# A change to a kernel

A Trainium2 kernel in raw Bass. Each change is traced through the code before it is run; then its result is given, and at the end why.

## The inputs

From the reference program:

~~~python
kernel_name = 'mk_adj_resnorm_d4_adj_512_6e130a'
~~~

The reference program's inputs, by name, type and shape:

~~~text
x: float32 [128, 64, 512]
adj: int32 [64, 64]
L0_gnn_W: float32 [512, 1024]
L0_gnn_b: float32 [512]
L1_gnn_W_heads: float32 [4, 512, 512]
L1_gnn_a_heads: float32 [4, 1024]
L1_gnn_W_out: float32 [2048, 512]
L1_gnn_a_out: float32 [1024]
L1_gnn_w1: float32 [512, 512]
L1_gnn_b1: float32 [512]
L1_gnn_w2: float32 [512, 512]
L1_gnn_b2: float32 [512]
L1_gnn_ln_gamma: float32 [512]
L1_gnn_ln_beta: float32 [512]
L2_gnn_W: float32 [512, 512]
L2_gnn_a_src: float32 [512]
L2_gnn_a_dst: float32 [512]
L3_gnn_W: float32 [512, 512]
L3_gnn_a_src: float32 [512]
L3_gnn_a_dst: float32 [512]
~~~

## The kernel

This version passes the check below. Parts that the changes do not touch are left out, as marked.

~~~python
from contextlib import ExitStack
import concourse.bass as bass
from concourse import mybir
F32 = mybir.dt.float32
F32R = mybir.dt.float32r
I32 = mybir.dt.int32
ALU = mybir.AluOpType
ACT = mybir.ActivationFunctionType
AX_X = mybir.AxisListType.X
P = 128
D = 512
KC = D // P
NODES = 64
HEADS = 4
# ... lines 15 to 19 left out
def ge(eng, sem, value):
    if not isinstance(value, int) or value > 0:
        eng.wait_ge(sem, value)
def capped(n, most):
    return min(n, most) if isinstance(n, int) else n
# ... lines 25 to 34 left out
class Attention:
# ... lines 36 to 118 left out
    def act_turned(self, nc, act, t):
        act.wait_ge(self.turned_done, t + 1)
        if isinstance(t, int) and t == 0:
            act.wait_ge(self.zeroed, 1)
        for g in range(2):
            r = slice(g * NODES, (g + 1) * NODES)
            nc.scalar.copy(self.turned[r, :, r], self.turned_psum[r, :, r]).then_inc(self.turned_ready, 1)
class HeadAttention:
# ... lines 127 to 202 left out
    def act_turned(self, nc, act, t, p, j, agg_done):
        act.wait_ge(self.turned_done, t + 1)
        ge(act, agg_done, 4 * (p - 1) + 2 + j + 1)
        for g in range(2):
            r = slice(g * NODES, (g + 1) * NODES)
            nc.scalar.copy(self.turned[r, j, :, :], self.turned_psum[r, :, r]).then_inc(self.turned_ready, 1)
# ... lines 209 to 248 left out
class SlotAttention:
# ... lines 250 to 277 left out
    def act_turned(self, nc, act, t):
        act.wait_ge(self.turned_done, t + 1)
        if isinstance(t, int) and t == 0:
            act.wait_ge(self.zeroed, 1)
        for g in range(2):
            r = slice(g * NODES, (g + 1) * NODES)
            nc.scalar.copy(self.turned[r, :, r], self.turned_psum[r, :, r]).then_inc(self.turned_ready, 1)
# ... lines 285 to 317 left out
def gnn_stack_kernel(nc, x, x_turned, adj, W0T, b0, Wh, ah, Wo, ao, w1, b1, w2, b2, gamma, beta,
                     W2, a2s, a2d, W3, a3s, a3d, out):
    B, N, _ = x.shape
    T = B * N // P
# ... lines 322 to 324 left out
    att_rows = nc.dram_tensor("att_scratch", (T * P, D), F32).ap()
    att_hi_rows = nc.dram_tensor("att_hi_scratch", (T * P, D), F32).ap()
    att_lo_rows = nc.dram_tensor("att_lo_scratch", (T * P, D), F32).ap()
# ... lines 328 to 331 left out
    with ExitStack() as top:
# ... lines 333 to 350 left out
        w_first_loaded = sem("w_first_loaded")
        x1_out = [sem(f"x1_out{b}") for b in range(2)]
        NV = 2 * HEADS
# ... lines 354 to 358 left out
        att_stored = sem("att_stored")
        stage_loaded = sem("stage_loaded")
        with ExitStack() as ctx:
# ... lines 362 to 370 left out
            stage = sb("stage", [P, D])
# ... lines 372 to 393 left out
            early_f = early_turn[:, 0, 0:NV]
# ... lines 395 to 420 left out
            def count(t, r):
                return 16 * (t // XR) + 16 if isinstance(t, int) else 8 * (t - r) + 16
            def turned_rows(t):
                return x_turned[bass.ts(t, P), :].rearrange("p (c n) -> p c n", n=P)
            def groups(eng, step, early={}):
                def group(G, vectors):
                    for r in range(GROUP):
                        step(G * GROUP + r, r, G * KC + r // 2 if vectors else None, G)
                        if isinstance(G, int) and G * GROUP + r in early:
# ... lines 430 to 436 left out
                for G in range(HEADS + 2, T // GROUP):
                    group(G, False)
            @block.sync
            def _(sp):
# ... lines 441 to 455 left out
                def step(t, r, q, G):
                    late = isinstance(G, int) and G >= HEADS
# ... lines 458 to 467 left out
                    if not isinstance(t, int) or t + 3 < T:
# ... lines 469 to 471 left out
                    if not isinstance(t, int) or t + XR < T:
# ... lines 473 to 482 left out
            def _(pool):
# ... lines 484 to 505 left out
                def load_block(q, source, k):
                    ge(pool, big_lo_ready, q)
                    pool.dma_start(stage[:], source[bass.ts(k, P), :]).then_inc(stage_loaded, 16)
                def split_hi(q):
                    pool.wait_ge(stage_loaded, 16 * q + 16)
                    nc.gpsimd.tensor_copy(big_hi[:, bass.ds(q, 1), :], stage[:, None, :]
                                          ).then_inc(big_hi_ready, 1)
                def split_lo(q):
                    pool.wait_ge(big_hi_ready, q + 1)
                    nc.gpsimd.tensor_tensor(big_lo[:, bass.ds(q, 1), :], stage[:, None, :],
# ... lines 516 to 531 left out
                def two(t, r, q, source, k):
                    load_block(q, source, k)
                    tile(t, r)
                    if not isinstance(t, int) or t > 0:
# ... lines 536 to 540 left out
                def rstd(t):
                    norm.pool_rstd(nc, pool, t, x1_ready, norm_consts)
                    if isinstance(t, int):
# ... lines 544 to 555 left out
                rstd(T - 1)
            @block.scalar
            def _(act):
                for k in range(2 * KC // WP):
                    first = (k * WP + KC) % (2 * KC)
                    if k == 0:
                        act.wait_ge(turned_loaded[0], 16)
                        nc.scalar.copy(xT[0][0][:], xf[0][:]).then_inc(xT_hi_ready, 1)
                    act.wait_ge(w0_loaded[k % 2], 16 * (k // 2 + 1))
                    nc.scalar.copy(w0[0][:, first:first + WP, :], w0f[k % 2]).then_inc(w0_hi_ready, 1)
                def x_hi(t, b):
                    act.wait_ge(turned_loaded[b], count(t, b))
                    ge(act, wi_done, t - 1)
                    nc.scalar.copy(xT[b][0][:], xf[b][:]).then_inc(xT_hi_ready, 1)
                def step(t, b, more=True):
# ... lines 571 to 574 left out
                    nc.scalar.copy(wj[0][:], wj_psum[:]).then_inc(wj_hi_ready, 1)
                def normalise(t, b):
                    act.wait_ge(norm.shift_ready, t + 1)
                    ge(act, x1_out[b], 16 * (t // 2) if isinstance(t, int) else 8 * (t - b))
# ... lines 579 to 585 left out
                with act.Fori(1, T // 2 - 8) as g:
# ... lines 587 to 590 left out
                def keep_early(i):
# ... lines 592 to 594 left out
                    nc.scalar.copy(early_xT, early_turn[:]).then_inc(early_kept, 1)
                for t in range(T - 16, T):
                    step(t, t % 2, t < T - 1)
# ... lines 598 to 602 left out
                    if t == 58:
                        at.act_turned(nc, act, 0, 0, 0, None)
                        at.act_exp(nc, act, 1)
                    if t == 61:
                        at.act_turned(nc, act, 1, 0, 1, None)
                normalise(T - 1, 1)
            @block.vector
            def _(dve):
# ... lines 611 to 663 left out
                def step(t, r, q, G):
                    b = r % 2
                    if not isinstance(t, int) or t + 1 < T:
# ... lines 667 to 684 left out
                    if isinstance(t, int):
# ... lines 686 to 697 left out
                def pairs(q, r):
                    return 32 * (q // KC + 1) if isinstance(q, int) else 8 * (q - r // 2) + 32
                groups(dve, step)
            @block.tensor
            def _(pe):
                def products(t, r):
# ... lines 704 to 707 left out
                    for part in range(2):
                        if isinstance(t, int) and t == 0:
# ... lines 710 to 714 left out
                    for part in range(2):
                        if isinstance(t, int) and t == 0:
# ... lines 717 to 730 left out
                with pe.Fori(1, T // UN - 4) as g:
                    for r in range(UN):
                        products(g * UN + r, r)
                def turn_early(i):
                    pe.wait_ge(early_loaded, 16 * i + 16)
                    if i > 0:
                        pe.wait_ge(at.f_ready[(i - 1) % 2], NV * ((i - 1) // 2 + 1))
# ... lines 738 to 747 left out
                for t in range(T - 16, T):
# ... lines 749 to 761 left out
        with ExitStack() as ctx:
# ... lines 763 to 769 left out
            PAIRS = T // 2
            EARLY = 4
# ... lines 772 to 783 left out
            v_row = sb("v_row", [P, NV, D])
# ... lines 785 to 796 left out
            a_loaded, v_diag_ready, v_spread, v_ready, terms_ready = (
                sem("a_loaded"), sem("v_diag_ready"), sem("v_spread"), sem("v_ready"), sem("terms_ready"))
# ... lines 799 to 804 left out
            wo_done, who_ready, fo_part, uo_done, exo_ready, nego_ready, att_ready = (
                sem("wo_done"), sem("who_ready"), sem("fo_part"), sem("uo_done"), sem("exo_ready"),
                sem("nego_ready"), sem("att_ready"))
            cols_loaded, att_hi_made, att_lo_made, att_b2_made, att_hi_stored, att_lo_stored = (
                sem("cols_loaded"), sem("att_hi_made"), sem("att_lo_made"), sem("att_b2_made"),
                sem("att_hi_stored"), sem("att_lo_stored"))
# ... lines 811 to 815 left out
            w_hi = late("w_hi", [P, 4 * KC, D], F32R)
            attS = [(late("att_hi0", [P, KC, 2 * P], F32R), late("att_lo0", [P, KC, 2 * P], F32R))]
            stage = [w_first, late("w_second", [P, KC, D])]
# ... lines 819 to 845 left out
            class Gat:
                def __init__(self, name, q, agg, small, sums, own, at, rows, terms, aggS, z):
# ... lines 848 to 856 left out
                    self.diag_v_ready, self.v_spread, self.v_ready, self.terms_ready = (
                        sem(name + "_diag_v_ready"), sem(name + "_v_spread"), sem(name + "_v_ready"),
                        sem(name + "_terms_ready"))
            g2 = Gat("g2", 2 * KC, agg_2, small_2, wop[0], g2_own, 128, g2_rows, g2_terms, g2_agg, g2_z)
            g3 = Gat("g3", 3 * KC, agg_3, small_3, wop[1], g3_own, 256, g3_rows, g3_terms, g3_agg, g3_z)
            g2.wide, g3.wide = wop, (wop[1], shared)
            weights = (w1, w2, W2, W3)
            w_loaded = [sem(f"w_loaded{b}") for b in range(2)]
            w_hi_parts, w_lo_parts, rows_loaded = sem("w_hi_parts"), sem("w_lo_parts"), sem("rows_loaded")
# ... lines 866 to 875 left out
            def run(eng, step, first=-2):
                for p in range(first, 2):
                    step(p)
                with eng.Fori(2, PAIRS - 2) as p:
                    step(p)
                for p in range(PAIRS - 2, PAIRS):
                    step(p)
            def pair(p):
                return not isinstance(p, int) or 0 <= p < PAIRS
            def fresh(p):
                return not isinstance(p, int) or 0 < p < PAIRS
            def later(p):
                return not isinstance(p, int) or p > 0
            def by_head(bank):
                return bank.rearrange("p (h c n) -> p h c n", h=2, c=KC)
            def run3(eng, step, ahead=1):
                stop = T // R - ahead
# ... lines 893 to 898 left out
                for n in range(stop * R, T + 6):
                    step(n, n % R)
            def live(n, lag):
                return not isinstance(n, int) or 0 <= n - lag < T
            def loads(t, r):
                return 16 * (t // 2 + 1) if isinstance(t, int) else 8 * (t - r % 2) + 16
            def pair_loads(i, r):
                return 64 * (i // 4 + 1) if isinstance(i, int) else 16 * (i - r % 4) + 64
# ... lines 907 to 912 left out
            def _(sp):
                for j in range(2):
                    sp.dma_start(xa[j][:], rows(x1_rows, j)).then_inc(xa_loaded[j], 16)
                for b in range(2):
                    sp.wait_ge(x1_out[b], 16 * PAIRS)
                sp.dma_start(xd[:], rows(x1_rows, EARLY)).then_inc(xd_loaded, 16)
# ... lines 919 to 922 left out
                def load_dots(t):
                    sp.wait_ge(terms_ready, NV * (t - EARLY))
# ... lines 925 to 928 left out
                def store_halves(s, j):
                    sp.wait_ge(att_hi_made, s + 1)
                    sp.dma_start(rows(att_hi_rows, s), att_hi[:].bitcast(F32)).then_inc(att_hi_stored, 16)
                    sp.wait_ge(att_lo_made, s + 1)
                    sp.dma_start(rows(att_lo_rows, s), who[j][:]).then_inc(att_lo_stored, 16)
                def store(s, j):
                    store_halves(s, j)
                    store_natural(s)
                def store_natural(s):
                    sp.wait_ge(att_b2_made, s + 1)
                    sp.dma_start(rows(att_rows, s), attT[:]).then_inc(att_stored, 16)
                def step(p):
                    if pair(p - 2):
                        store(2 * p - 3, 1)
# ... lines 943 to 947 left out
                    if isinstance(p, int) and p == PAIRS - 1:
                        sp.wait_ge(at.prob_ready, T)
                        sp.dma_start(w_first[:], chunked(w1)).then_inc(w_first_loaded, 16)
                    if pair(p - 1):
                        store(2 * p - 2, 0)
# ... lines 953 to 965 left out
                def load_weights(k):
                    sp.dma_start(stage[k % 2][:], chunked(weights[k])).then_inc(w_loaded[k % 2], 16)
                def step3(n, r):
                    if live(n, 6):
                        sp.wait_ge(g3.x_ready, n - 5)
                        sp.dma_start(rows(out_rows, n - 6), res[:]).then_inc(res_stored, 16)
                    if live(n, 0) and live(n, -2):
                        sp.wait_ge(att_turned, n + 1)
                        load_natural(n + 2, r % 2)
                        if r % 2 == 1 and live(n, -6):
                            sp.wait_ge(h1_done, n + 3)
                            load_split(n + 5, (r // 2 + 1) % 2)
                        sp.wait_ge(x1b_ready, n + 1)
                        load_x1(n + 2, r % 2)
                m = PAIRS - 1
                sp.wait_ge(wo_done, 8 * m + 2)
                sp.wait_ge(att_hi_stored, 64)
                sp.wait_ge(att_lo_stored, 64)
                sp.wait_ge(att_stored, 32)
                load_split(0, 0)
                load_natural(0, 0)
                sp.wait_ge(agg_done, 4 * PAIRS)
                sp.dma_start(gamma_row[:], gamma.partition_broadcast(P)).then_inc(rows_loaded, 16)
                sp.wait_ge(terms_ready, NV * (T - EARLY))
                sp.dma_start(beta_row[:], beta.partition_broadcast(P)).then_inc(rows_loaded, 16)
# ... lines 991 to 994 left out
                sp.wait_ge(wo_done, 8 * PAIRS)
                load_split(2, 1)
                store_natural(2 * m - 1)
                load_natural(1, 1)
                load_x1(1, 1)
                sp.wait_ge(w_lo_parts, KC)
                load_weights(2)
                sp.wait_ge(h1_done, 2)
                load_split(4, 0)
                step3(0, 0)
                store(2 * m, 0)
                sp.wait_ge(w_lo_parts, 2 * KC)
                load_weights(3)
                step3(1, 1)
                store(2 * m + 1, 1)
                sp.wait_ge(att_hi_stored, 16 * T)
                sp.wait_ge(att_lo_stored, 16 * T)
                sp.wait_ge(att_stored, 16 * T)
                run3(sp, step3, ahead=2)
                sp.wait_ge(res_stored, 16 * T)
            @block.gpsimd
            def _(pool):
                nc.gpsimd.sem_clear(layer0_sems)
                ao_.pool_zero(nc)
                def products_of(t, p, j, ks):
                    for k in ks:
                        if isinstance(t, int) and t == EARLY:
                            pool.wait_ge(v_ready, k + 1)
                        if k == ks[0]:
                            pool.wait_ge(xd_loaded, 16 * (t - EARLY + 1))
                        if k >= TR:
                            ge(pool, at.f_ready[j], NV * p + k - TR + 1)
                        elif not isinstance(t, int) or t > EARLY:
                            ge(pool, at.f_ready[1 - j], NV * (p - 1 + j) + NV + k - TR + 1)
                        nc.gpsimd.tensor_tensor(terms[:, k % TR, :], xd[:], v_row[:, k, :], ALU.mult
                                                ).then_inc(terms_ready, 1)
                def split_att(s, j):
                    pool.wait_ge(att_hi_made, s + 1)
                    nc.gpsimd.tensor_tensor(who[j][:].bitcast(F32R), attT[:], att_hi[:].bitcast(F32), ALU.subtract
                                            ).then_inc(att_lo_made, 1)
                    if isinstance(s, int) and s == 0:
                        pool.wait_ge(cols_loaded, 32)
                    pool.wait_ge(att_lo_made, s + 1)
                    nc.gpsimd.tensor_tensor(attT[:].rearrange("p (c n) -> p c n", c=KC),
                                            attT[:].rearrange("p (c n) -> p c n", c=KC),
                                            b2_col[:, :, None].to_broadcast([P, KC, P]), ALU.add
                                            ).then_inc(att_b2_made, 1)
                def step(p):
# ... lines 1043 to 1049 left out
                    if pair(p - 2):
                        split_att(2 * (p - 2) + 1, 1)
# ... lines 1052 to 1059 left out
                    if pair(p + 1):
                        if later(p):
                            products_of(2 * p + 3, p + 1, 1, range(7, NV))
# ... lines 1063 to 1078 left out
                    if fresh(p + 2):
                        products_of(2 * p + 4, p + 2, 0, range(6, NV))
                    if pair(m):
                        split_att(2 * m, 0)
# ... lines 1083 to 1086 left out
                def products3(g, t, k, x, ready):
                    if isinstance(t, int) and t == 0:
# ... lines 1089 to 1091 left out
                    nc.gpsimd.tensor_tensor(g.terms[:, k, :], x, g.v_row[:, k, :], ALU.mult
                                            ).then_inc(g.terms_ready, 1)
# ... lines 1094 to 1099 left out
                def shift_x1(n, r):
                    pool.wait_ge(x1_loaded[r % 2], loads(n, r))
                    ge(pool, z1_ready, n)
                    nc.gpsimd.tensor_tensor(x1b[:], x1[r % 2][:], beta_row[:], ALU.add).then_inc(x1b_ready, 1)
                def step3(n, r):
# ... lines 1105 to 1112 left out
                    if live(n, 0):
                        shift_x1(n, r)
                    if live(n, 3):
                        g2.norm.pool_rstd(nc, pool, n - 3, g2.x_ready, norm_consts)
                    if live(n, 1):
                        for k in range(2):
                            products3(g2, n - 1, k, x2[(r - 1) % R][:], x2_ready)
                        diag3(g2, n - 1)
                    if live(n, 3):
                        for k in range(2):
                            products3(g3, n - 3, k, x3[(r - 3) % R][:], g2.x_ready)
                m = PAIRS - 1
                split_att(2 * m - 1, 1)
                g2.att.pool_zero(nc)
                pool.wait_ge(h_done, 8 * PAIRS)
                pool.wait_ge(at.turned_done, T)
                g3.att.pool_zero(nc)
                ao_.pool_diag(nc, pool, 2 * m, i64)
                ao_.pool_prob(nc, pool, 2 * m)
                ao_.pool_diag(nc, pool, 2 * m + 1, i64)
                pool.wait_ge(rows_loaded, 32)
                shift_x1(0, 0)
                ao_.pool_prob(nc, pool, 2 * m + 1)
# ... lines 1136 to 1145 stand in the diff
            @block.scalar
            def _(act):
                def dots(t, p, j, ks):
                    for k in ks:
                        if k == 0:
                            ge(act, at.diag_ready, t - 1)
                        if k == HEADS:
                            ge(act, at.summed, t - 1)
                        act.wait_ge(terms_ready, NV * (t - EARLY) + k + 1)
                        nc.scalar.activation(terms[:, k % TR, :], terms[:, k % TR, :], ACT.Identity,
                                             accum_out=at.f[:, j, k:k + 1]).then_inc(at.f_ready[j], 1)
                def y_hi(p, q, j, side):
# ... lines 1158 to 1161 left out
                    nc.scalar.copy(yT[0][:, side, :, own].rearrange("p c (g n) -> p g c n", g=2),
# ... lines 1163 to 1168 left out
                def h_hi(k, half):
                    act.wait_ge(hv_ready, 2 * k + half + 1)
                    ge(act, wo_done, 2 * (k - 1) + half + 1)
                    nc.scalar.copy(hT[0][:, 2 * half:2 * half + 2, :].rearrange("p c n -> p (c n)"), ex[half][:]
                                   ).then_inc(hT_hi_ready, 1)
                def keep_wo(m, j):
                    act.wait_ge(wo_done, 8 * m + 8)
                    ge(act, att_lo_stored, 16 * (2 * (m - 1) + j + 1))
                    nc.scalar.copy(who[j][:], wop[j][:]).then_inc(who_ready, 1)
                def out_exp(s):
                    act.wait_ge(uo_done, s + 1)
                    ge(act, att_stored, 16 * s)
                    nc.scalar.activation(attT[:], shared[:], ACT.Exp).then_inc(exo_ready, 1)
                def split_att(s, pairs_done):
                    act.wait_ge(att_ready, s + 1)
                    act.wait_ge(ao_.f_ready, 2 * pairs_done)
                    ge(act, att_hi_stored, 16 * s)
                    nc.scalar.copy(att_hi[:], attT[:]).then_inc(att_hi_made, 1)
                def keep_v(ks):
                    for k in ks:
                        act.wait_ge(v_spread, k + 1)
                        nc.scalar.copy(v_row[:, k, :], wop[k % 2][:]).then_inc(v_ready, 1)
                def step(p):
# ... lines 1192 to 1197 left out
                    if pair(p - 2):
                        out_exp(2 * (p - 2) + 1)
# ... lines 1200 to 1215 left out
                    if pair(p - 2):
                        split_att(2 * (p - 2) + 1, p - 1)
# ... lines 1218 to 1225 left out
                    if pair(m):
                        keep_wo(m, 0)
                    if pair(p):
                        h_hi(k, 1)
                    if pair(m):
                        keep_wo(m, 1)
# ... lines 1232 to 1245 left out
                    if pair(p + 1):
                        at.act_turned(nc, act, 2 * p + 2, p + 1, 0, agg_done)
# ... lines 1248 to 1273 left out
                    if pair(m):
                        ao_.act_turned(nc, act, 2 * m)
                    if fresh(p + 2):
                        dots(*d0, (2,))
                    if pair(p + 1):
                        at.act_turned(nc, act, 2 * p + 3, p + 1, 1, agg_done)
# ... lines 1280 to 1285 left out
                    if pair(m):
                        out_exp(2 * m)
# ... lines 1288 to 1300 left out
                    if pair(m):
                        ao_.act_turned(nc, act, 2 * m + 1)
                        split_att(2 * m, m + 1)
# ... lines 1304 to 1321 left out
                def agg_hi3(g, t):
                    act.wait_ge(g.agg_done, t + 1)
                    ge(act, g.sums_done, t)
                    nc.scalar.copy(g.aggS[0][:], g.agg[:]).then_inc(g.agg_hi_ready, 1)
                def turned3(g, t):
                    ge(act, g.agg_done, t)
                    g.att.act_turned(nc, act, t)
                def dot3(g, t, k):
                    ge(act, (g.att.diag_ready, g.att.summed)[k], t)
                    act.wait_ge(g.terms_ready, 2 * t + k + 1)
                    nc.scalar.activation(g.terms[:, k, :], g.terms[:, k, :], ACT.Identity,
                                         accum_out=g.att.f[:, k:k + 1]).then_inc(g.att.f_ready, 1)
# ... lines 1334 to 1343 left out
                def keep_att(n):
                    act.wait_ge(att_turned, n + 1)
                    ge(act, y_ready, n)
                    nc.scalar.copy(att_n[:], turn_h.rearrange("p c n -> p (c n)")).then_inc(att_kept, 1)
# ... lines 1348 to 1351 left out
                    for c in range(2):
                        own = slice(c * 2 * P, (c + 1) * 2 * P)
                        ins = nc.scalar.activation(h1[:, own], bank[:, own], ACT.Relu,
                                                   bias=b1_col[:, first + c:first + c + 1])
                    ins.then_inc(h1_ready, 1)
                def h1_hi(i, r):
                    _, own, b = halves(i, r)
                    act.wait_ge(h1_ready, i + 1)
# ... lines 1360 to 1365 stand in the diff
                        nc.scalar.copy(g.v_row[:, s, :], g.wide[s][:]).then_inc(g.v_ready, 1)
# ... lines 1367 to 1373 stand in the diff
                    if live(n, 2):
                        g2.att.act_exp(nc, act, n - 2)
                    if live(n, 4):
                        dot3(g3, n - 4, 1)
                    if live(n, 6):
                        ge(act, res_stored, 16 * (n - 6))
                        normalise3(g3.norm, n - 6, g3.z[:], res[:], g3.x_ready)
                    if live(n, 2):
                        prob3(g2, n - 2)
                    if live(n, -2):
                        h1_relu(n + 2, r + 2)
                    if live(n, 1):
                        ge(act, g2.z_ready, n - 4)
                        normalise3(n_1, n - 1, z1[:], x2[(r - 1) % R][:], x2_ready)
                    if live(n, 2):
                        turned3(g2, n - 2)
# ... lines 1390 to 1393 left out
                    if live(n, 2):
                        agg_hi3(g2, n - 2)
                    if live(n, 4):
                        prob3(g3, n - 4)
                        turned3(g3, n - 4)
                    if live(n, 1):
                        dot3(g2, n - 1, 0)
                    if live(n, 3):
                        ge(act, g3.z_ready, n - 6)
                        normalise3(g2.norm, n - 3, g2.z[:], x3[(r - 3) % R][:], g2.x_ready)
                    if live(n, 1):
# ... lines 1405 to 1417 stand in the diff
                weights_hi(0)
# ... lines 1419 to 1429 stand in the diff
                ao_.act_turned(nc, act, 2 * m)
                weights_hi(1)
                h1_relu(2, 2)
                h1_hi(2, 2)
# ... lines 1434 to 1452 stand in the diff
                def diagonals_v(ks):
                    for k in ks:
                        h, half = k % HEADS, 1 - k // HEADS
                        ge(dve, v_spread, k - 1)
                        nc.vector.tensor_tensor(who[k % 2][:].rearrange("p (c n) -> p c n", c=KC),
                                                ident[:, None, :].to_broadcast([P, KC, P]),
                                                v_cols[:, h * KC:(h + 1) * KC, half:half + 1]
                                                .to_broadcast([P, KC, P]), ALU.mult).then_inc(v_diag_ready, 1)
# ... lines 1461 to 1481 left out
                def out_f(s, j, junk=junk, fresh_junk=False):
                    dve.wait_ge(who_ready, s + 1)
# ... lines 1484 to 1486 left out
                    if not fresh_junk:
                        ge(dve, att_hi_stored, 16 * (s - j))
# ... lines 1489 to 1496 left out
                def out_elu(s):
                    dve.wait_ge(exo_ready, s + 1)
                    nc.vector.tensor_scalar(attT[:], attT[:], 1.0, -1.0, ALU.min, ALU.add
                                            ).then_inc(nego_ready, 1)
                    dve.wait_ge(nego_ready, s + 1)
                    nc.vector.tensor_tensor(attT[:], shared[:], attT[:], ALU.max).then_inc(att_ready, 1)
                def step(p):
# ... lines 1504 to 1513 left out
                    if pair(p - 2):
                        out_elu(2 * (p - 2) + 1)
# ... lines 1516 to 1560 left out
                    if pair(m):
                        out_elu(2 * m)
# ... lines 1563 to 1586 left out
                def weights_lo(k):
                    for c in range(KC):
                        dve.wait_ge(w_hi_parts, k * KC + c + 1)
                        nc.vector.tensor_tensor(w_lo[:, k * KC + c, :], stage[k % 2][:, c, :],
                                                w_hi[:, k * KC + c, :].bitcast(F32), ALU.subtract
                                                ).then_inc(w_lo_parts, 1)
                def diagonals(g, k):
                    for s in range(2):
                        first = (HEADS + k - 2) * KC
                        nc.vector.tensor_tensor(diag_v[s][:], ident[:, None, :].to_broadcast([P, KC, P]),
                                                v_cols[:, first:first + KC, s:s + 1].to_broadcast([P, KC, P]),
                                                ALU.mult).then_inc(g.diag_v_ready, 1)
# ... lines 1599 to 1618 left out
                def residual(g, t, x):
                    if g is g3 and isinstance(t, int) and t == 0:
                        dve.wait_ge(att_lo_stored, 16 * T)
# ... lines 1622 to 1640 left out
                def first_norm(t):
                    dve.wait_ge(y_done, t + 1)
                    dve.wait_ge(att_kept, t + 1)
                    ge(dve, z1_ready, t)
                    nc.vector.tensor_tensor(y[:], bank_b[:], att_n[:], ALU.add).then_inc(y_ready, 1)
                    dve.wait_ge(y_ready, t + 1)
                    n_y.dve_stats(nc, dve, t, y[:])
                    n_y.dve_mean(nc, dve, t, scaled)
                    dve.wait_ge(n_y.mv_ready, t + 1)
                    nc.vector.scalar_tensor_tensor(y[:], y[:], n_y.mv[:, 0:1], gamma_row[:],
                                                   ALU.subtract, ALU.mult).then_inc(scaled, 1)
                def second_norm(t):
                    dve.wait_ge(scaled, t + 1)
                    dve.wait_ge(n_y.rstd_ready, t + 1)
                    dve.wait_ge(x1b_ready, t + 1)
                    ge(dve, x2_ready, t)
                    nc.vector.scalar_tensor_tensor(z1[:], y[:], n_y.rstd, x1b[:], ALU.mult, ALU.add).then_inc(z1_ready, 1)
                    dve.wait_ge(z1_ready, t + 1)
                    n_1.dve_stats(nc, dve, t, z1[:])
                    n_1.dve_mean(nc, dve, t, x2_ready)
                def step3(n, r):
                    if live(n, 1):
                        first_norm(n - 1)
                    if live(n, 2):
                        scores(g2, n - 2)
                        leaky(g2, n - 2)
                        peak(g2, n - 2)
                    if live(n, 5):
                        agg_lo(g3, n - 5)
                    if live(n, 1):
                        second_norm(n - 1)
                    if live(n, 2):
                        after_exp(g2, n - 2)
# ... lines 1674 to 1677 left out
                    if live(n, 3):
                        residual(g2, n - 3, x2[(r - 3) % R][:])
                        stats(g2, n - 3)
                        g2.norm.dve_mean(nc, dve, n - 3, g2.x_ready)
                    if live(n, -2):
                        h1_lo(n + 2, r + 2)
                    if live(n, 4):
                        after_exp(g3, n - 4)
                    if live(n, 2):
                        agg_lo(g2, n - 2)
                    if live(n, 5):
# ... lines 1689 to 1694 stand in the diff
                weights_lo(0)
                out_elu(2 * m - 1)
                out_f(2 * m, 0, ex[0][:], True)
                ao_.dve_before_exp(nc, dve, 2 * m, fill1)
                h1_lo(0, 0)
                ao_.dve_after_exp(nc, dve, 2 * m)
                out_f(2 * m + 1, 1, ex[0][:], True)
                h1_lo(1, 1)
# ... lines 1703 to 1719 stand in the diff
                run3(dve, step3)
            @block.tensor
            def _(pe):
                def aggregate(p, q, j):
                    pe.wait_ge(at.turned_ready, 2 * (2 * p + j + 1))
                    pe.wait_ge(xa_loaded[j], 16 * p + 16)
                    ge(pe, y_lo_ready, 2 * (4 * p + 2 * q + j))
                    for c in range(KC):
# ... lines 1728 to 1748 left out
                def out_part(m, h, c):
                    k = 4 * m + h
                    pe.wait_ge(hT_lo_ready, 2 * k + c // 2 + 1)
                    for j in range(2):
                        if h == 0 and c == 0:
                            ge(pe, who_ready, 2 * (m - 1) + j + 1)
# ... lines 1755 to 1762 left out
                def out_sums(s, j):
                    pe.wait_ge(ao_.turned_ready, 2 * s + 2)
                    for c in range(KC):
                        ins = nc.tensor.matmul(shared[:, c * P:(c + 1) * P], who[j][:, c * P:(c + 1) * P],
                                               ao_.turned[:, 0, :], start=True, stop=True)
                    ins.then_inc(uo_done, 1)
# ... lines 1769 to 1774 left out
                def step(p):
# ... lines 1776 to 1794 left out
                    if pair(p + 1):
                        ge(pe, att_ready, 2 * (p - 2) + 2)
                        at.pe_turn(nc, pe, 2 * p + 2, ident)
                    if not later(p):
                        pe.wait_ge(v_ready, NV)
# ... lines 1800 to 1802 left out
                    if pair(m):
                        ge(pe, at.summed, capped(2 * p + 3, T))
# ... lines 1805 to 1814 left out
                    if pair(m):
                        pe.wait_ge(at.summed, capped(2 * p + 4, T))
# ... lines 1817 to 1829 left out
                    if pair(m):
                        pe.wait_ge(at.turned_ready, capped(2 * (2 * p + 4), 2 * T))
                        out_sums(2 * m, 0)
# ... lines 1833 to 1847 left out
                    if pair(m):
                        pe.wait_ge(att_ready, 2 * m + 1)
                        out_sums(2 * m + 1, 1)
# ... lines 1851 to 1867 left out
                def project3(g, t, part):
                    if part == 0:
                        pe.wait_ge(g.agg_lo_ready, t + 1)
                        ge(pe, g.z_ready, t)
                        if isinstance(t, int) and t == 0:
                            pe.wait_ge(w_lo_parts, g.q + KC)
                            pe.wait_ge(g.v_ready, 2)
                    ins = product(nc, g.sums[:], g.aggS, (w_hi, w_lo),
# ... lines 1876 to 1884 left out
                def turn_att(n, r):
                    pe.wait_ge(att_loaded[r % 2], loads(n, r))
                    pe.wait_ge(h1_ready, 1 if isinstance(n, int) and n == 0 else capped(n + 2, T))
                    for c in range(KC):
                        ins = nc.tensor.transpose(turn_h[:, c, :], att[r % 2][:, c * P:(c + 1) * P], ident[:])
                    ins.then_inc(att_turned, 1)
                def first_half(i, r, bank=hp[1]):
                    first, _, b = halves(i, r)
                    pe.wait_ge(attS_loaded[b], pair_loads(i, r))
                    ge(pe, att_kept, i - 1)
                    for s in range(2):
                        f = slice((first + s) * P, (first + s + 1) * P)
                        for c in range(KC):
                            passes = split_passes(w_hi[:, c, f], w_lo[:, c, f],
                                                  attS[b][0][:, c, :], attS[b][1][:, c, :])
                            for q, (x, y) in enumerate(passes):
                                ins = nc.tensor.matmul(bank[:, s * 2 * P:(s + 1) * 2 * P], x, y,
                                                       start=c == 0 and q == 0, stop=c == KC - 1 and q == 2)
                    ins.then_inc(h1_done, 1)
                def second_product(n, r, part):
                    if part == 0:
                        pe.wait_ge(h1T_lo_ready, whole(n, r) + 2)
                        ge(pe, y_ready, n)
                    _, _, b = halves(n, r)
                    own = slice(r % 2 * P, r % 2 * P + P)
                    ins = product(nc, bank_b[:], [half[:, :, own] for half in h1T[b]], (w_hi, w_lo),
                                  [(c, KC + c) for c in range(2 * part, 2 * part + 2)],
                                  first=part == 0, last=part == 1)
                    if part == 1:
                        ins.then_inc(y_done, 1)
                def spread_rows(g):
                    for s in range(2):
                        pe.wait_ge(g.diag_v_ready, s + 1)
# ... lines 1918 to 1927 stand in the diff
                        aggregate3(g3, n - 5, x3[(r - 5) % R])
                    if live(n, 3):
# ... lines 1930 to 1936 stand in the diff
                    if isinstance(n, int) and n < 5:
                        second_product(n, r, 0)
                        second_product(n, r, 1)
                    if isinstance(n, int) and n == 2:
                        pe.wait_ge(att_ready, 2 * PAIRS)
                        spread_rows(g3)
                    if live(n, 2):
                        g2.att.pe_turn(nc, pe, n - 2, ident)
                    if live(n, 5):
                        project3(g3, n - 5, 1)
                    if live(n, 2):
                        aggregate3(g2, n - 2, x2[(r - 2) % R])
                    if live(n, 0) and not (isinstance(n, int) and n < 5):
                        second_product(n, r, 0)
                    if live(n, 4):
                        g3.att.pe_turn(nc, pe, n - 4, ident)
                    if live(n, 0) and not (isinstance(n, int) and n < 5):
                        second_product(n, r, 1)
                m = PAIRS - 1
                for c in range(KC):
                    out_part(m, 3, c)
                pe.wait_ge(hv_ready, 8 * PAIRS)
                pe.wait_ge(w_lo_parts, KC)
                first_half(0, 0)
                pe.wait_ge(at.summed, T)
                ao_.pe_scores(nc, pe, 2 * m, same_graph)
                first_half(1, 1, hp[0])
                turn_att(0, 0)
                pe.wait_ge(at.turned_ready, 2 * T)
                ao_.pe_turn(nc, pe, 2 * m, ident)
                first_half(2, 2)
                out_sums(2 * m, 0)
                pe.wait_ge(ao_.turned_ready, 2 * (2 * m + 1))
                ao_.pe_scores(nc, pe, 2 * m + 1, same_graph)
                pe.wait_ge(w_lo_parts, 2 * KC)
# ... lines 1972 to 1986 stand in the diff
_INS = ['x', 'adj', 'L0_gnn_W', 'L0_gnn_b', 'L1_gnn_W_heads', 'L1_gnn_a_heads', 'L1_gnn_W_out', 'L1_gnn_a_out',
        'L1_gnn_w1', 'L1_gnn_b1', 'L1_gnn_w2', 'L1_gnn_b2', 'L1_gnn_ln_gamma', 'L1_gnn_ln_beta',
        'L2_gnn_W', 'L2_gnn_a_src', 'L2_gnn_a_dst', 'L3_gnn_W', 'L3_gnn_a_src', 'L3_gnn_a_dst']
def kernel(**inputs):
    import numpy as _np
    import concourse.bacc as _bacc
    from concourse import mybir as _mybir
    from concourse.bass_utils import run_bass_kernel_spmd as _run
    nc = _bacc.Bacc("TRN2", target_bir_lowering=False, num_devices=1)
    arrays, args = {}, []
    for name in _INS:
        a = _np.asarray(inputs[name])
        if name == 'L0_gnn_W':
            a = a.T
# ... lines 2001 to 2015 left out
~~~

## The check

Each version is built for the chip and then run in the instruction-level simulator with its race detector on. The run must end, and the outputs must be finite and agree with the reference within bounds. A version can fail by a data race, a semaphore race, a deadlock, NaN or inf, wrong values, a read of memory that it has not written, or a refusal by the build. The simulator fills memory that was never written with NaN and refuses most reads of bytes that still belong to an earlier tile.

## Change 1, to the kernel above

~~~diff
--- before.py
+++ after.py
@@ -1136,10 +1136,10 @@
                 n_y.pool_rstd(nc, pool, 0, z1_ready, norm_consts)
                 split_att(2 * m, 0)
                 n_1.pool_rstd(nc, pool, 0, x2_ready, norm_consts)
-                shift_x1(1, 1)
                 for k in range(2):
                     products3(g2, 0, k, x2[0][:], x2_ready)
                 diag3(g2, 0)
+                shift_x1(1, 1)
                 split_att(2 * m + 1, 1)
                 pool.wait_ge(wo_done, 8 * PAIRS)
                 run3(pool, step3)
@@ -1360,6 +1360,13 @@
                     ge(act, y_done, whole(i, r) - 2)
                     nc.scalar.copy(h1T[b][0][:, own, :].rearrange("p c n -> p (c n)"), h1[:]
                                    ).then_inc(h1T_hi_ready, 1)
+                def weights_hi(k):
+                    if k == 0:
+                        act.wait_ge(w_first_loaded, 16)
+                    else:
+                        act.wait_ge(w_loaded[k % 2], 16 * ((k + 1) // 2))
+                    for c in range(KC):
+                        nc.scalar.copy(w_hi[:, k * KC + c, :], stage[k % 2][:, c, :]).then_inc(w_hi_parts, 1)
                 def keep_rows(g):
                     for s in range(2):
                         act.wait_ge(g.v_spread, s + 1)
@@ -1367,7 +1374,7 @@
                 def step3(n, r):
                     if live(n, 4):
                         dot3(g3, n - 4, 0)
-                    if live(n, 0):
+                    if live(n, 0) and not (isinstance(n, int) and n == 2):
                         keep_att(n)
                     if live(n, 5):
                         agg_hi3(g3, n - 5)
@@ -1405,13 +1412,7 @@
                         dot3(g2, n - 1, 1)
                     if isinstance(n, int) and n == 2:
                         keep_rows(g3)
-                def weights_hi(k):
-                    if k == 0:
-                        act.wait_ge(w_first_loaded, 16)
-                    else:
-                        act.wait_ge(w_loaded[k % 2], 16 * ((k + 1) // 2))
-                    for c in range(KC):
-                        nc.scalar.copy(w_hi[:, k * KC + c, :], stage[k % 2][:, c, :]).then_inc(w_hi_parts, 1)
+                        weights_hi(3)
                 m = PAIRS - 1
                 h_hi(4 * m + 3, 1)
                 act.wait_ge(h_done, 8 * PAIRS)
@@ -1419,11 +1420,11 @@
                 out_exp(2 * m - 1)
                 split_att(2 * m - 1, m)
                 keep_wo(m, 0)
-                keep_wo(m, 1)
                 act.wait_ge(cols_loaded, 32)
                 h1_relu(0, 0)
                 h1_hi(0, 0)
                 ao_.act_exp(nc, act, 2 * m)
+                keep_wo(m, 1)
                 h1_relu(1, 1, hp[0])
                 keep_att(0)
                 h1_hi(1, 1)
@@ -1434,19 +1435,19 @@
                 ao_.act_exp(nc, act, 2 * m + 1)
                 out_exp(2 * m)
                 keep_att(1)
-                ao_.act_turned(nc, act, 2 * m + 1)
-                split_att(2 * m, PAIRS)
+                act.wait_ge(terms_ready, NV * (T - EARLY))
+                keep_rows(g2)
                 h1_relu(3, 3)
                 h1_hi(3, 3)
-                act.wait_ge(terms_ready, NV * (T - EARLY))
-                keep_rows(g2)
+                ao_.act_turned(nc, act, 2 * m + 1)
                 normalise3(n_1, 0, z1[:], x2[0][:], x2_ready)
+                split_att(2 * m, PAIRS)
+                keep_att(2)
                 weights_hi(2)
+                dot3(g2, 0, 0)
                 out_exp(2 * m + 1)
-                dot3(g2, 0, 0)
-                weights_hi(3)
+                dot3(g2, 0, 1)
                 split_att(2 * m + 1, PAIRS)
-                dot3(g2, 0, 1)
                 run3(act, step3)
             @block.vector
             def _(dve):
@@ -1689,6 +1690,8 @@
                         residual(g3, n - 5, x3[(r - 5) % R][:])
                         stats(g3, n - 5)
                         g3.norm.dve_mean(nc, dve, n - 5, g3.x_ready)
+                    if isinstance(n, int) and n == 2:
+                        weights_lo(3)
                 m = PAIRS - 1
                 h_lo(4 * m + 3, 1)
                 dve.wait_ge(h_done, 8 * PAIRS)
@@ -1703,17 +1706,16 @@
                 weights_lo(1)
                 ao_.dve_before_exp(nc, dve, 2 * m + 1, fill1)
                 h1_lo(2, 2)
+                dve.wait_ge(terms_ready, NV * (T - EARLY))
+                diagonals(g2, 2)
                 ao_.dve_after_exp(nc, dve, 2 * m + 1)
                 out_elu(2 * m)
-                dve.wait_ge(terms_ready, NV * (T - EARLY))
                 dve.wait_ge(rows_loaded, 32)
                 first_norm(0)
-                diagonals(g2, 2)
                 h1_lo(3, 3)
                 second_norm(0)
                 weights_lo(2)
                 out_elu(2 * m + 1)
-                weights_lo(3)
                 for s in range(2):
                     dve.wait_ge(g2.v_spread, s + 1)
                 diagonals(g3, 3)
@@ -1918,10 +1920,12 @@
                         nc.tensor.matmul(g.wide[s][:], ones[:], diag_v[s][:].rearrange("p c n -> p (c n)"),
                                          start=True, stop=True).then_inc(g.v_spread, 1)
                 def step3(n, r):
-                    if live(n, 0):
+                    if live(n, 0) and not (isinstance(n, int) and n == 2):
                         turn_att(n, r)
                     if live(n, 3):
                         project3(g2, n - 3, 0)
+                    if isinstance(n, int) and n == 2:
+                        first_half(n + 2, r + 2)
                     if live(n, 2):
                         spread(g2, n - 2)
                     if live(n, 5):
@@ -1930,7 +1934,7 @@
                         project3(g2, n - 3, 1)
                     if live(n, 4):
                         spread(g3, n - 4)
-                    if live(n, -2):
+                    if live(n, -2) and not (isinstance(n, int) and n == 2):
                         first_half(n + 2, r + 2)
                     if live(n, 5):
                         project3(g3, n - 5, 0)
@@ -1972,15 +1976,16 @@
                 second_product(0, 0, 0)
                 second_product(0, 0, 1)
                 turn_att(1, 1)
+                pe.wait_ge(who_ready, 2 * PAIRS)
+                spread_rows(g2)
+                first_half(3, 3)
                 pe.wait_ge(ao_.summed, 2 * m + 2)
                 ao_.pe_turn(nc, pe, 2 * m + 1, ident)
-                first_half(3, 3)
-                pe.wait_ge(who_ready, 2 * PAIRS)
+                turn_att(2, 2)
+                second_product(1, 1, 0)
+                second_product(1, 1, 1)
                 pe.wait_ge(att_ready, 2 * m + 1)
                 out_sums(2 * m + 1, 1)
-                spread_rows(g2)
-                second_product(1, 1, 0)
-                second_product(1, 1, 1)
                 pe.wait_ge(y_lo_ready, 8 * PAIRS)
                 pe.wait_ge(ao_.turned_ready, 2 * T)
                 run3(pe, step3)
~~~

### Trace

1. The diff, in order.
 - Pool prologue: `shift_x1(1, 1)` moves behind `products3(g2, 0, ...)` and `diag3(g2, 0)` (x1b, `x1b_ready`).
 - ACT: `weights_hi` is defined earlier, body unchanged (`w_hi`, `stage`, `w_hi_parts`).
 - ACT `step3`: `keep_att` is skipped at n=2, and `weights_hi(3)` is added at its end for n=2.
 - ACT prologue: `keep_wo(m, 1)` moves behind `act_exp(2m)`. `keep_rows(g2)` with its `terms_ready` wait moves before `h1_relu(3)`. `act_turned(2m+1)` and `split_att(2m)` move later, and `split_att(2m)` now follows `normalise3(n_1, 0)`. `keep_att(2)` is inserted before `weights_hi(2)`. The `dot3` calls and `out_exp(2m+1)` are reordered.
 - DVE: `weights_lo(3)` moves to the end of `step3` at n=2. `diagonals(g2, 2)` and its wait move before `dve_after_exp(2m+1)`.
 - PE `step3`: `turn_att` is skipped at n=2 and `first_half(4)` comes earlier.
 - PE prologue: `spread_rows(g2)`, `first_half(3)`, `turn_att(2, 2)` and `second_product(1)` are rearranged (`turn_h`, `hp`, `wop`, `bank_b`).

2. Pool, `shift_x1(1, 1)`. It does `ge(pool, z1_ready, 1)`, met by `second_norm(0)`. SP `step3(1, 1)` waits `x1b_ready` 2 before `load_x1(3, 1)`, so that load only comes later. `x1b` is consumed by `second_norm(1)`, which waits `x1b_ready` 2. The move closes on those waits.

3. `weights_hi` is a closure called only after its definition; calls from `step3` come in `run3`, so the name resolves.

4. Does `keep_wo(m, 1)` arrive too late? DVE `out_f(2m+1)` waits `who_ready` 2m+2, but it stands after `dve_after_exp(2m)`, which needs `act_exp(2m)`. ACT now issues `act_exp(2m)` and then `keep_wo(m, 1)`. `act_exp(2m)` rests on scores that follow `out_f(2m)`, which waits only `who_ready` 2m+1, supplied by `keep_wo(m, 0)`. No cycle appears here. `spread_rows(g2)` writes `wop` behind `pe.wait_ge(who_ready, 2 * PAIRS)`, so both `wop` reads have finished.

5. `turn_h` reuse. `turn_att(2)` waits `h1_ready` 4, incremented by `h1_relu(3)`, which ACT issues after `keep_att(1)`. The ScalarE queue is strict FIFO in the Trainium skill's PSUM page, so the older read precedes. `turn_att(3)` waits `h1_ready` 5, from `h1_relu(4)` after `keep_att(2)`. The hp banks: `first_half(3)` waits `att_kept` 2, from `keep_att(1)`, which follows `h1_relu(2)`. `first_half(4)` waits `att_kept` 3, which follows `h1_relu(3)`. The PSUM overwrites are ordered.

6. Can `keep_att(2)` run where it now stands? Its lines are `act.wait_ge(att_turned, n + 1)`, `ge(act, y_ready, n)`, then the copy into `att_n`. With n=2 it needs `att_turned` 3 and `y_ready` 2.
 - `att_turned` 3 comes from `turn_att(2, 2)`, now in the PE prologue. Its input is `load_natural(2, 0)` in SP `step3(0, 0)`, which waits `att_turned` 1. That side is available.
 - `y_ready` is incremented by `first_norm(t)`, once per t, and the function itself then waits `y_ready` t+1. So a count of 2 means `first_norm(1)` has finished; it is the reader of the previous `att_n`.

7. Where is `first_norm(1)`? The DVE prologue calls only `first_norm(0)`. The hunk prints the prologue's end complete: `first_norm(0)`, `h1_lo(3, 3)`, `second_norm(0)`, `weights_lo(2)`, `out_elu(2 * m + 1)`, the two `g2.v_spread` waits, `diagonals(g3, 3)`, then `run3(dve, step3)`. In `step3`, `if live(n, 1): first_norm(n - 1)` gives `first_norm(1)` at n=2. So it lies behind `weights_lo(2)` on the same in-order engine.

8. What does `weights_lo(2)` wait for? `dve.wait_ge(w_hi_parts, k * KC + c + 1)` with k=2, KC=4, c=0 is a wait for 9. `weights_hi(0)` and `weights_hi(1)` supply 4 each, 8 in all. The ninth comes from `weights_hi(2)`. On ACT the new order is `keep_att(2)` and then `weights_hi(2)`.
 - ACT at `keep_att(2)`: `y_ready` is 1, needs 2, from DVE `first_norm(1)`.
 - DVE at `weights_lo(2)`: `w_hi_parts` is 8, needs 9, from ACT `weights_hi(2)`.
 Each stands behind the other's wait. Before the change `keep_att(2)` ran in `step3(2)`, after both `weights_hi(2)` and `weights_hi(3)`, so no such ring existed. No other increment of either semaphore is printed, and the per-t counts leave no room for one.

9. A second question: `normalise3(n_1, 0)` now precedes `split_att(2m, PAIRS)` on ACT. Pool runs `n_y.pool_rstd(0)`, `split_att(2 * m, 0)`, `n_1.pool_rstd(0)`. Pool's `split_att` waits `att_hi_made` 2m+1, which the ACT `split_att(2m)` produces. If `normalise3(n_1, 0)` waits on a result of `n_1.pool_rstd(0)`, as its purpose suggests, ACT stops even sooner: ACT waits for Pool's rstd, and Pool waits for ACT's split. The body of `normalise3` is left out, so this ring is likely but not shown; it is the same kind of failure.

10. Remaining places. `diagonals(g2, 2)` follows `before_exp(2m+1)` and `h1_lo(2, 2)`, with its `terms_ready` wait kept. PE `spread_rows(g2)` waits `diag_v_ready`, which DVE supplies without needing `keep_rows`; ACT `keep_rows(g2)` then finds `v_spread` 2. `second_product(1)` waits `h1T_lo_ready` and `y_ready` 1, from `first_norm(0)`, which depends only on `second_product(0)` and `keep_att(0)`. `weights_hi(3)` and `weights_lo(3)` both sit at the end of `step3(2)`, behind the stop.

11. Weighing. The ring of step 8 is complete in printed lines and holds on every schedule: `keep_att(2)` needs `first_norm(1)`, which needs `weights_lo(2)`, which needs `weights_hi(2)`, which stands after `keep_att(2)`. The ring of step 9 would stop the same engines earlier. Neither depends on timing, and no race was found ahead of them. The forecast is a deadlock in the prologue between layers.

Verdict before the run: it deadlocks (chance of passing: 2 in 100).

### Result

The version deadlocked.

~~~text
DeadlockException: Deadlock detected!
simulate(): machine quiescent with 52 timeline(s) still parked — deadlock:
  core 0 I-11571: parked on SemWait { wait: SyncWait { sync_type: semaphore, id: 123, ant_name: Some("att_kept"), wait_mode: sem_ge_imm, wait_value: Some(3), wait_reg: None }, receive_overhead_ns: 29 }
  core 0 I-11588
~~~

## Trying a fix

Steps 6 to 8 found the ring: `att_kept` 3 fits `first_half(4)`, which `keep_att(2)` must feed; `I-11588` is cut off. Step 9's likely ring is mended too. `keep_att(2)` belongs behind `weights_hi(2)` and `out_exp(2 * m + 1)`, and `split_att(2 * m, PAIRS)` before `normalise3`.

~~~diff
--- before.py
+++ after.py
@@ -1441,10 +1441,10 @@
                 h1_hi(3, 3)
                 ao_.act_turned(nc, act, 2 * m + 1)
+                split_att(2 * m, PAIRS)
                 normalise3(n_1, 0, z1[:], x2[0][:], x2_ready)
-                split_att(2 * m, PAIRS)
-                keep_att(2)
                 weights_hi(2)
                 dot3(g2, 0, 0)
                 out_exp(2 * m + 1)
+                keep_att(2)
                 dot3(g2, 0, 1)
                 split_att(2 * m + 1, PAIRS)
~~~

DVE now receives `w_hi_parts` 12 and the exponent for `out_elu(2 * m + 1)` before ACT waits for `y_ready` 2, so `first_norm(1)` can run. PE has already issued `out_sums(2 * m + 1, 1)` ahead of `first_half(4)`. Pool gets `att_hi_made` before its `n_1` work. The remaining risk is a race over left-out storage, chiefly from the later `weights_hi(3)` or the moved PE products; no further ring is visible, so passing is more likely than not. Chance of passing: 74 in 100.

The patched version passed the check.

The pass confirms that the two moves together end the deadlock; neither was tested alone, so step 9's ring, a guess at the left-out body of `normalise3`, stays unproven. The patched version was not run on a chip. The patch cures the fault and keeps `keep_att(2)` in the prologue, but gives up `normalise3` ahead of `split_att(2 * m, PAIRS)`. Moving Pool's `split_att(2 * m, 0)` behind `n_1.pool_rstd` might have kept that order.

## Why change 1 failed

An engine takes its queue in order, as the trace drew from the Trainium skill's PSUM page for ScalarE, so a wait also holds back every later increment of that engine. Before the change, `keep_att(2)` stood in `step3(2)`, behind `weights_hi(2)` and `out_exp(2 * m + 1)`. A chip would hang too: the Trainium skill's hang page lists unsatisfiable semaphore waits as a cause.

The trace in hindsight. The forecast was right. Steps 6, 7 and 8 decided it, and the recount agrees. Step 10 has one false phrase: `first_norm(0)` "depends only on `second_product(0)` and `keep_att(0)`". In the DVE prologue it also stands behind `dve.wait_ge(rows_loaded, 32)` and `out_elu(2 * m)`; the ring is unaffected. Step 6 overstates one point: `y_ready` 2 shows that the add in `first_norm(1)`, the reader of `att_n`, has finished, not the whole function, whose statistics follow that increment. Step 11 is wrong that the ring of step 9 would stop the same engines earlier: that ring joins ACT and Pool, and DVE would still stop at `weights_lo(2)`. Step 9 rested on the left-out body of `normalise3` and said so. The results do not settle which ring stopped ACT, since the patched version has neither: ACT there runs `split_att(2 * m, PAIRS)` before `normalise3`, and `keep_att(2)` after `out_exp(2 * m + 1)`.

To carry over. When a consumer such as `keep_att(2)` is hoisted above a producer on one engine's queue, list its waits and check that the engine supplying them is not itself queued, directly or through another engine, behind a wait on that producer; count the increments already supplied.
